# A change to a kernel

A Trainium2 kernel in raw Bass. Each change is traced through the code before it is run; then its result is given, and at the end why.

## The inputs

From the reference program:

~~~python
kernel_name = 'mk_seq_postln_d1_jaxref_r8_e1e9b4'
~~~

The reference program's inputs, by name, type and shape:

~~~text
L0_attn_hidden_states: float32 [4, 1024, 256]
L0_attn_wq: float32 [256, 256]
L0_attn_wk: float32 [256, 64]
L0_attn_wv: float32 [256, 64]
L0_attn_wo: float32 [256, 256]
L0_ffn_gate_w: int32 [1024, 256]
L0_ffn_gate_scale: float32 [1024]
L0_ffn_up_w: int32 [1024, 256]
L0_ffn_up_scale: float32 [1024]
L0_ffn_down_w: int32 [256, 1024]
L0_ffn_down_scale: float32 [256]
~~~

## The kernel

This version passes the check below. Parts that the changes do not touch are left out, as marked.

~~~python
from contextlib import ExitStack
import concourse.bass as bass
from concourse import mybir
B, S, E = 4, 1024, 256
T = B * S
H, HKV, D = 16, 4, 16
G = H // HKV
I = 1024
ZERO_POINT = 128.0
EPS = 1e-5
P = 128
CH = 512
KE = E // P
KI = I // P
HALF = D // 2
PAIRS = B * HKV // 2
UNITS = 2
QH = S // CH
KT = S // P
COMBOS = 3
GROUPS = 2
GROUP = P // GROUPS
ROWS = COMBOS * D
Q_LOADS = 16 * GROUPS * 2
K_LOADS = 16 * GROUPS
K_COMBOS = ((0, 1), (2,))
SHIFT = 2
SHIFTS = 16 * GROUPS * SHIFT
QT = CH // P
MAXES = G * QT * QH
RING = MAXES + 1
BANKS = 3
EARLY = 5
MIXED = (0, 2, 4, 6)
PER = UNITS * G * S // P
HALVES = UNITS * QH
STORES = 16 * (G + 1)
QK = 3
PARTS = (2, 4, 7)
LAG = 2
TT = CH // P
fp32 = mybir.dt.float32
f32r = mybir.dt.float32r
i32 = mybir.dt.int32
ALU = mybir.AluOpType
ACT = mybir.ActivationFunctionType
AX = mybir.AxisListType
def layer(nc, x, xT, wq, wk, wv, wo, gate_w, gate_scale, up_w, up_scale, down_w, down_scale,
          cos, sin_q, cos_k, sin_k, identity, out):
    ctx = ExitStack()
    with ctx:
        def sb(name, shape, dt=fp32, scope=ctx):
            return scope.enter_context(nc.sbuf_tensor(name, shape, dt))
        def sem(name):
            return ctx.enter_context(nc.semaphore(name))
        q_parts = nc.dram_tensor("q_parts", (B * H, 2, D, S), fp32).ap()
        k_parts = nc.dram_tensor("k_parts", (B, COMBOS * D, HKV, S + CH), fp32).ap()
        sums_d = nc.dram_tensor("sums_d", (UNITS * G, S), fp32).ap()
        inv_d = nc.dram_tensor("inv_d", (UNITS * G, S), fp32).ap()
        v_all = sb("v_all", [P, B * HKV, KT, 2 * D])
        attn = sb("attn", [P, PAIRS, S])
        wo_sb = sb("wo_sb", [P, KE, E])
        wo_h, wo_l = sb("wo_h", [P, KE, E], f32r), sb("wo_l", [P, KE, E], f32r)
# ... lines 64 to 101 left out
        k_max = [sb(f"k_max{s}", [P, S + CH], f32r, two) for s in range(UNITS)]
# ... lines 103 to 126 left out
        pair_bank = [ctx.enter_context(nc.psum_tensor(f"pair_bank{c}", [P, 2, CH], fp32)) for c in range(2)]
        ring_bank = [ctx.enter_context(nc.psum_tensor(f"ring_bank{c}", [P, CH], fp32)) for c in range(BANKS)]
        pv_bank = ctx.enter_context(nc.psum_tensor("pv_bank", [P, CH], fp32))
# ... lines 130 to 139 left out
        q_loaded = [sem(f"q_loaded{k}") for k in range(HALVES)]
        kmax_loaded = [sem(f"kmax_loaded{s}") for s in range(UNITS)]
        kv_loaded = [sem(f"kv_loaded{s}") for s in range(UNITS)]
        shift_loaded = [sem(f"shift_loaded{k}") for k in range(HALVES)]
        scores_ready, probs_ready, pv_done = sem("scores_ready"), sem("probs_ready"), sem("pv_done")
        above_ready = sem("above_ready")
        ring_ready, ring_used, row_max_ready = sem("ring_ready"), sem("ring_used"), sem("row_max_ready")
        shift_h_ready = sem("shift_h_ready")
        pv_copied = sem("pv_copied")
        attn_stored = [sem(f"attn_stored{c}") for c in range(QH)]
        sums_loaded, inv_ready, inv_stored, inv_loaded, norm_done = (sem(n) for n in ("sums_loaded", "inv_ready", "inv_stored", "inv_loaded", "norm_done"))
        raw_loaded, w_cast, w_high, w_split = sem("raw_loaded"), sem("w_cast"), sem("w_high"), sem("w_split")
        low_ready, low_loaded, any_low_ready, use_low_ready = sem("low_ready"), sem("low_loaded"), sem("any_low_ready"), sem("use_low_ready")
        wo_h_ready, wo_split, attn_h_ready = sem("wo_h_ready"), sem("wo_split"), sem("attn_h_ready")
        attn_in_ready, res_loaded = sem("attn_in_ready"), [sem(f"res_loaded{c}") for c in range(2)]
        wo_ready, res_added, stats_ready, mv_ready = sem("wo_ready"), sem("res_added"), sem("stats_ready"), sem("mv_ready")
        offset_ready, offset2_ready = sem("offset_ready"), sem("offset2_ready")
        eps_added, rstd_ready, x1_ready = sem("eps_added"), sem("rstd_ready"), sem("x1_ready")
# ... lines 158 to 164 left out
        out_v = out.rearrange("(c t p) e -> c p t e", p=P, t=TT)
        def paired(half, t, r):
            return half < 2 or (r == 0 and t in MIXED)
        def blocks(half, t):
            return [(r, (2 if paired(half, t, r) else 0) if i == 0 else 1) for i in range(2) for r in range(GROUPS)]
        by_act, places, splits = [], {}, {}
        def place(key, act):
            places[key] = len(by_act)
            by_act.append(act)
        for n in range(-2, HALVES * PAIRS):
            for t in range(KT):
                for e in range(4):
                    if n > -2 and t == 1 and e == 1 and n + 1 < HALVES * PAIRS:
                        place((n + 1, "split"), False)
                    if n + 2 < HALVES * PAIRS:
                        place((n + 2, 4 * t + e), blocks(n + 2, t)[e][1] == 2)
        def taken(pos):
            part = by_act[:pos + 1]
            return (above_ready, sum(part)) if by_act[pos] else (ring_used, len(part) - sum(part))
        def taken_through(key):
            pos = places[key]
            return ring_used, pos + 1 - sum(by_act[:pos + 1])
        last_reader = {}
        for (half, e), pos in places.items():
            if e != "split" and by_act[pos]:
                last_reader[taken(pos)[1]] = taken(places[half, e + GROUPS])
        def max_pair(t):
            return t % QT, t // QT
        def stores(slot):
            return 16 * (2 if slot % QK < 2 else COMBOS)
        def each(n, body):
            for i in range(n):
                body(i, i == 0, i == n - 1)
        block = ctx.enter_context(nc.Block())
        @block.sync
        def _(sp):
            def load_q(pair, k):
                s, qh = k // QH, k % QH
                for r in range(GROUPS):
                    head = (UNITS * pair + s) * G + 2 * r
                    src = q_parts[head:head + 2, :, :, qh * CH:(qh + 1) * CH]
                    row = r * GROUP
                    sp.dma_start(q_sb[k][row:row + 2 * D].bitcast(fp32), src.rearrange("j c r t -> (c r) j t")).then_inc(q_loaded[k], 16)
                    sp.dma_start(q_sb[k][row + 2 * D:row + ROWS].bitcast(fp32), src[:, 0].rearrange("j r t -> r j t")).then_inc(q_loaded[k], 16)
            def load_k(dst, pair, s, done):
                width = S + CH if dst is k_max else S
                for r in range(GROUPS):
                    head = UNITS * pair + s
                    src = k_parts[head // HKV, :, head % HKV, 0:width]
                    sp.dma_start(dst[s][r * GROUP:r * GROUP + ROWS].bitcast(fp32), src).then_inc(done[s], 16)
            def load_kv(pair, s):
                load_k(k_sb, pair, s, kv_loaded)
            def load_x(b, c):
                sp.dma_start(x_in[c][:], xT_v[:, :, bass.ds(b * S + c * CH, CH)]).then_inc(x_loaded[c], 16)
# ... lines 219 to 227 left out
            def projections(b, first, last):
# ... lines 229 to 254 left out
                store_gap(b)
            def store_k(part, b, cols, buf, done):
                for combo in K_COMBOS[part]:
                    dst = k_parts[b, combo * D:(combo + 1) * D, :, cols].rearrange("r h t -> (r h) t")
                    sp.dma_start(dst, buf[0:HKV * D, :].bitcast(fp32)).then_inc(done, 16)
            def store_gap(b):
                for part, buf, ready in ((0, gap_h, gap_h_ready), (1, gap_l, gap_l_ready)):
                    sp.wait_ge(ready, b + 1)
                    store_k(part, b, slice(S, S + CH), buf, gap_stored)
# ... lines 264 to 268 left out
            def store_pv(pair, k):
                s, qh = k // QH, k % QH
                cols = slice(qh * CH, (qh + 1) * CH)
                sp.wait_ge(pv_copied, HALVES * pair + k + 1)
                for j in range(G):
                    rows = slice(s * 64 + j * D, s * 64 + (j + 1) * D)
                    sp.dma_start(attn[rows, pair, cols], pv_sb[qh][32 * j:32 * j + D, :]).then_inc(attn_stored[qh], 16)
                sp.dma_start(sums_d[s * G:(s + 1) * G, cols], pv_sb[qh][D::2 * D, :]).then_inc(attn_stored[qh], 16)
            def load_sums(pair):
                for c in range(QH):
                    sp.wait_ge(attn_stored[c], 2 * STORES * pair + 2 * STORES)
                sp.dma_start(sums[:], sums_d.rearrange("h (i u) -> (h i) u", u=PER)).then_inc(sums_loaded, 16)
            def spread_inverses(pair):
                sp.wait_ge(inv_ready, pair + 1)
                if not (isinstance(pair, int) and pair == 0):
                    sp.wait_ge(norm_done, pair)
                sp.dma_start(inv_d.rearrange("h (i u) -> (h i) u", u=PER), inv_sums[:]).then_inc(inv_stored, 16)
                sp.wait_ge(inv_stored, 16 * pair + 16)
                for h in range(UNITS * G):
                    sp.dma_start(inv_rows[h * D:(h + 1) * D, :], inv_d[h:h + 1].broadcast_to([D, S])).then_inc(inv_loaded, 16)
            def load_shift(pair, k, split):
                sp.wait_ge(*split)
                for r in range(GROUPS):
                    heads = G // GROUPS * QT
                    for o in range(SHIFT):
                        row = r * GROUP + ROWS + o
                        dst = q_sb[k][row:row + 1].rearrange("o j (q p) -> o (j q) p", p=P)
                        sp.dma_start(dst.bitcast(fp32), shift[k % 2][r * heads:(r + 1) * heads, o, :].bitcast(fp32)).then_inc(shift_loaded[k], 16)
            load_shift(0, 0, taken_through((0, "split")))
            def attention(p, first, last):
                for k in range(HALVES):
                    n = HALVES * p + k
                    if not (first and k == 0):
                        if not last or k == 0:
                            sp.wait_ge(scores_ready, 16 * n)
                    if k == 0:
                        load_q(p, HALVES - 1)
                    elif not last:
                        load_q(p + 1, k - 1)
                    if k == 0:
                        if not last:
                            sp.wait_ge(*taken_through((n + 1, MAXES - 1)))
                            load_k(k_max, p + 1, 0, kmax_loaded)
                        if not first:
                            sp.wait_ge(pv_done, 8 * n)
                        load_kv(p, 1)
                    if k == QH and not last:
                        sp.wait_ge(pv_done, 8 * n)
                        load_kv(p + 1, 0)
                        sp.wait_ge(*taken_through((n + 1, MAXES - 1)))
                        load_k(k_max, p + 1, 1, kmax_loaded)
                    if k == 1 and not first:
                        sp.wait_ge(sums_loaded, 16 * p)
                    if not first or k > 0:
                        store_pv(p - 1 if k == 0 else p, (k - 1) % HALVES)
                    if k == 0 and not first:
                        load_sums(p - 1)
                    if k == QH and last:
                        sp.wait_ge(w_split, 6)
                        for c in range(2):
                            sp.dma_start(x_res[c][:], x_v[c]).then_inc(res_loaded[c], 16)
                    if k == 1 and not first:
                        spread_inverses(p - 1)
                    if k == HALVES - 1 and last:
                        sp.wait_ge(low_ready, 3)
                        sp.dma_start(low_row[:].rearrange("o (p n) -> o p n", n=3), low_max[:]).then_inc(low_loaded, 16)
                    if k < HALVES - 1:
                        load_shift(p, k + 1, taken_through((n + 1, "split")))
                    elif not last:
                        load_shift(p + 1, 0, taken_through((n + 1, "split")))
            each(PAIRS, attention)
            store_pv(PAIRS - 1, HALVES - 1)
            load_sums(PAIRS - 1)
            spread_inverses(PAIRS - 1)
            def store_y(m, c, count):
                sp.wait_ge(y_ready, count)
                sp.dma_start(out_v[m], y[c][:]).then_inc(out_stored[c], 16)
            def ffn(b, first, last):
                for c in range(2):
                    m = 2 * b + c
                    if not last:
                        sp.wait_ge(x1_ready, TT * m + TT)
                        sp.dma_start(x_res[c][:], x_v[m + 2]).then_inc(res_loaded[c], 16)
                    if not first:
                        store_y(m - 2, c, TT * (m - 1))
# ... lines 354 to 359 left out
        def _(pool):
# ... lines 361 to 363 left out
            for s in range(UNITS):
                for r in range(GROUPS):
                    upper = slice(r * GROUP + GROUP // 2, (r + 1) * GROUP)
                    pool.memset(k_sb[s][upper].bitcast(fp32), -1.0).then_inc(memsets, 1)
                    pool.memset(k_max[s][upper].bitcast(fp32), 0.0).then_inc(memsets, 1)
            for k in range(HALVES):
                for r in range(GROUPS):
                    upper = slice(r * GROUP + GROUP // 2, (r + 1) * GROUP)
                    pool.memset(q_sb[k][upper].bitcast(fp32), 0.0).then_inc(memsets, 1)
            pool.wait_ge(memsets, 18)
            def low_part(n, slot, j, guard):
                rows = P if j < 2 else HKV * D
                if guard is not None:
                    pool.wait_ge(*guard)
                pool.wait_ge(hi_ready, n + 1)
                src = rotated[j] if j < 2 else rotated_k[slot // QK]
                pool.tensor_tensor(low[slot][0:rows], src[0:rows], high[slot][0:rows].bitcast(fp32), ALU.subtract).then_inc(lo_ready[j], 1)
            def projections(b, first, last):
                for c in range(2):
                    for j in range(QK):
# ... lines 384 to 392 left out
                        pool.tensor_tensor(dst[0:rows], by_cos[slot % 2][0:rows], by_sin[slot % 2][0:rows],
                                           ALU.add if j else ALU.subtract).then_inc(rot_ready, 1)
                        if j == 0 and c:
                            low_part(n - 1, QK - 1, QK - 1, None if first else (stored[QK - 1], stores(QK - 1) * b))
# ... lines 397 to 408 left out
            for n, (w, w_h, w_l) in enumerate(((gate_w, gate_h, gate_l), (up_w, up_h, up_l), (down_w, down_h, down_l))):
                flat_h, flat_l = (t[:].rearrange("p k n -> p (k n)") for t in (w_h, w_l))
                rows = w.shape[0] // 2
                for half in range(2):
# ... lines 413 to 419 left out
                    if i:
                        pool.wait_ge(w_split, i)
                    pool.tensor_scalar(w_f[:], w_raw[:], -ZERO_POINT, None, ALU.add).then_inc(w_cast, 1)
                    pool.wait_ge(w_cast, i + 1)
                    pool.tensor_copy(flat_h[:, cols], w_f[:]).then_inc(w_high, 1)
# ... lines 425 to 430 left out
            def normalize_last(c):
                pool.wait_ge(attn_stored[c], 2 * STORES * PAIRS)
                pool.wait_ge(inv_loaded, 16 * UNITS * G * PAIRS)
                part = attn[:, PAIRS - 1, c * CH:(c + 1) * CH]
                pool.tensor_tensor(part, part, inv_rows[:, c * CH:(c + 1) * CH], ALU.mult).then_inc(norm_done, 1)
            def normalize(p, first, last):
                for c in range(QH):
                    pool.wait_ge(attn_stored[c], 2 * STORES * p + 2 * STORES)
                pool.wait_ge(inv_loaded, 16 * UNITS * G * (p + 1))
                pool.tensor_tensor(attn[:, p, :], attn[:, p, :], inv_rows[:], ALU.mult).then_inc(norm_done, 1)
            def bring_attn(m, c, k):
                if m > 1:
                    pool.wait_ge(wo_ready, 2 * m - 2)
                src = attn[:, 2 * (m // 2) + k, c * CH:(c + 1) * CH]
                pool.wait_ge(norm_done, min(2 * (m // 2) + 2, PAIRS) + (1 if m >= 2 * B - 2 else 0))
                pool.tensor_copy(attn_h[c][:, k, :], src).then_inc(attn_h_ready, 1)
                pool.wait_ge(attn_h_ready, 2 * m + k + 1)
                pool.tensor_tensor(attn_l[c][:, k, :], src, attn_h[c][:, k, :].bitcast(fp32), ALU.subtract).then_inc(attn_in_ready, 1)
            def rsqrt(m, ve, r, mm, off, added, done, used, off_done):
                pool.wait_ge(added, 2 * m + 2)
                if m:
                    pool.wait_ge(used, TT * m)
                pool.tensor_tensor(r[:], ve[:], neg_half[:], ALU.pow).then_inc(done, 1)
                pool.wait_ge(done, m + 1)
                pool.tensor_tensor(off[:], mm[:], r[:], ALU.mult).then_inc(off_done, 1)
            def rsqrt1(m):
                rsqrt(m, var_eps, rstd, minus_mean, offset, eps_added, rstd_ready, x1_ready, offset_ready)
            def rsqrt2(m):
                rsqrt(m, var_eps2, rstd2, minus_mean2, offset2, eps2_added, rstd2_ready, y_ready, offset2_ready)
# ... lines 460 to 486 left out
        def _(dve):
# ... lines 488 to 515 left out
            def key_gap(b):
                dve.wait_ge(rot_ready, 2 * QK * (b + 1))
                if b:
                    dve.wait_ge(gap_stored, 16 * COMBOS * b)
                dve.tensor_tensor(gap[:], rotated_k[0][0:HKV * D], rotated_k[1][0:HKV * D], ALU.subtract).then_inc(gap_ready, 1)
                dve.wait_ge(gap_h_ready, b + 1)
                dve.tensor_tensor(gap_l[:], gap[:], gap_h[:].bitcast(fp32), ALU.subtract).then_inc(gap_l_ready, 1)
# ... lines 523 to 526 left out
            dve.wait_ge(cleared, 2)
            def entry(key):
                dve.wait_ge(ring_ready, places[key] + 1)
                return ring_bank[places[key] % BANKS]
            def take_max(half, e):
                t = e // 4
                r, kind = blocks(half, t)[e % 4]
                if kind == 2:
                    return
                bank = entry((half, e))
                qt, i = max_pair(t)
                col = ((GROUPS * r + i) * QT + qt) * QH + kind
                if paired(half, t, r):
                    sem_above, count = taken(places[half, e - GROUPS])
                    dve.wait_ge(sem_above, count)
                    buf = above[(count - 1) % 2]
                    dve.tensor_tensor_reduce(out=buf[:], in0=bank[:], in1=buf[:], scale=1.0, scalar=-3.0e38, op0=ALU.add, op1=ALU.max,
                                             accum_out=block_max[half % 2][:, col:col + 1]).then_inc(ring_used, 1)
                else:
                    dve.reduce_max(block_max[half % 2][:, col:col + 1], bank[:], axis=AX.X).then_inc(ring_used, 1)
            def row_maxima(half):
                dve.wait_ge(*taken_through((half, MAXES - 1)))
                dve.tensor_reduce(row_max[half % 2][:], block_max[half % 2][:].rearrange("p (r k) -> p r k", k=QH), AX.X, ALU.max).then_inc(row_max_ready, 1)
            def split_shift(bank, half, index, guard):
                if guard is not None:
                    dve.wait_ge(*guard)
                dve.tensor_copy(shift[half % 2][:, 0, :], bank[0:G * QT, 0:P]).then_inc(shift_h_ready, 1)
                dve.wait_ge(shift_h_ready, index + 1)
                dve.tensor_tensor(shift[half % 2][:, 1, :], bank[0:G * QT, 0:P], shift[half % 2][:, 0, :].bitcast(fp32), ALU.subtract).then_inc(ring_used, 1)
            for half in range(2):
                for e in range(MAXES):
                    if (half, e) == (1, EARLY):
                        split_shift(entry((0, "split")), 0, 0, None)
                    take_max(half, e)
                row_maxima(half)
            def attention(p, first, last):
                for k in range(HALVES):
                    n = HALVES * p + k
                    more = not (last and k >= HALVES - 2)
                    nxt = not (last and k == HALVES - 1)
                    if more:
                        for e in range(EARLY):
                            take_max(n + 2, e)
                    if nxt:
                        guard = None if first and k == 0 else (shift_loaded[(k - 1) % HALVES], SHIFTS * (p + (1 if k else 0)))
                        split_shift(entry((n + 1, "split")), k + 1, n + 1, guard)
                    if k == 1 and not first:
                        invert(p - 1, p)
                    if more:
                        for e in range(EARLY, MAXES):
                            take_max(n + 2, e)
                        row_maxima(n + 2)
            def invert(pair, done):
                dve.wait_ge(sums_loaded, 16 * done)
                if not (isinstance(done, int) and done == 1):
                    dve.wait_ge(inv_stored, 16 * (done - 1))
                dve.reciprocal(inv_sums[:], sums[:]).then_inc(inv_ready, 1)
            each(PAIRS, attention)
            dve.wait_ge(w_split, 6)
            for n, w_l in enumerate((gate_l, up_l, down_l)):
                dve.tensor_reduce(low_max[:, n:n + 1], w_l[:].bitcast(fp32), AX.XY, ALU.max, apply_absolute_value=True).then_inc(low_ready, 1)
            dve.wait_ge(weights_loaded, 16 * 5)
            def bn_stats(src, st, ready):
                for t in range(TT):
                    dve.bn_stats(st[:, t, :], src[:, t, :]).then_inc(ready, 1)
            def bn_aggregate(m, st, st_ready, mv, ready, ve, mm, used, added):
                dve.wait_ge(st_ready, TT * m + TT)
                dve.memset(wait_carrier[:], 0.0)
                for t in range(TT):
                    dve.bn_aggr(mv[:, t, :], st[:, t, :]).then_inc(ready, 1)
                dve.wait_ge(ready, TT * m + TT)
                if m:
                    dve.wait_ge(used, m)
                dve.tensor_scalar(mm[:], mv[:, :, 0], -1.0, None, ALU.mult).then_inc(added, 1)
                dve.tensor_scalar(ve[:], mv[:, :, 1], EPS, None, ALU.add).then_inc(added, 1)
            def add_residual(m, c):
                dve.wait_ge(res_loaded[c], 8 * (m - c) + 16)
                for h in range(2):
                    dve.wait_ge(wo_ready, 2 * m + h + 1)
                    part = x_res[c][:, 2 * h:2 * h + 2, :].rearrange("p t e -> p (t e)")
                    dve.tensor_tensor(part, ring_bank[h][:], part, ALU.add).then_inc(res_added, 1)
            def norm1_stats(m, c):
                dve.wait_ge(res_added, 2 * m + 2)
                bn_stats(x_res[c], stats, stats_ready)
            def norm1_aggregate(m):
                bn_aggregate(m, stats, stats_ready, mean_var, mv_ready, var_eps, minus_mean, offset_ready, eps_added)
            def split_x1T(m, c):
                for k in range(KE):
                    dve.wait_ge(x1T_h_ready, 2 * m + k + 1)
                    dve.tensor_tensor(x1T_l[c][:, k, :], ring_bank[k][:], x1T_h[c][:, k, :].bitcast(fp32), ALU.subtract).then_inc(x1T_l_ready, 1)
            def scale_down(m, c, fresh, count):
                if not fresh:
                    dve.wait_ge(out_stored[c], count)
                for t in range(TT):
                    dve.wait_ge(down_ready, 2 * m + t // 2 + 1)
                    dve.tensor_tensor(y[c][:, t, :], sum_bank[t // 2][:, (t % 2) * E:(t % 2 + 1) * E], down_s[:], ALU.mult).then_inc(scaled, 1)
            def add_x1(m, c):
                flat = y[c][:].rearrange("p t e -> p (t e)")
                dve.wait_ge(scaled, TT * m + TT)
                dve.tensor_tensor(flat, flat, x1[c][:].rearrange("p t e -> p (t e)"), ALU.add).then_inc(sum_ready, 1)
            def norm2_stats(m, c):
                dve.wait_ge(sum_ready, m + 1)
                bn_stats(y[c], stats2, stats2_ready)
            def norm2_aggregate(m):
                bn_aggregate(m, stats2, stats2_ready, mean_var2, mv2_ready, var_eps2, minus_mean2, offset2_ready, eps2_added)
# ... lines 632 to 636 left out
            dve.wait_ge(any_low_ready, 1)
            dve.tensor_scalar(use_low[:], any_low[:], 0.0, None, ALU.is_gt).then_inc(use_low_ready, 1)
            dve.wait_ge(offset_ready, 1)
            for t in range(TT):
# ... lines 641 to 679 left out
        def _(act):
            def projections(b, first, last):
                for c in range(2):
                    for j in range(QK):
# ... lines 684 to 687 left out
                        if not first:
                            act.wait_ge(stored[slot], stores(slot) * b)
                        src = rotated[j] if j < 2 else rotated_k[c]
                        act.activation(high[slot][0:rows], src[0:rows], ACT.Copy).then_inc(hi_ready, 1)
                        if j == 1 and c == 0 and not first:
# ... lines 693 to 698 left out
            def gap_high(b):
                act.wait_ge(gap_ready, b + 1)
                if b:
                    act.wait_ge(gap_stored, 16 * COMBOS * b)
                act.activation(gap_h[:], gap[:], ACT.Copy).then_inc(gap_h_ready, 1)
            each(B, projections)
            gap_high(B - 1)
            def difference(half, t):
                for e in range(2):
                    r, kind = blocks(half, t)[e]
                    if kind == 2:
                        key = (half, 4 * t + e)
                        act.wait_ge(ring_ready, places[key] + 1)
                        count = taken(places[key])[1]
                        if count > 2:
                            act.wait_ge(*last_reader[count - 2])
                        act.activation(above[(count - 1) % 2][:], ring_bank[places[key] % BANKS][:], ACT.Relu).then_inc(above_ready, 1)
            for half in range(2):
                for t in range(KT):
                    difference(half, t)
            def split_x1T(m, c):
                for k in range(KE):
                    act.wait_ge(x1T_ready, 2 * m + k + 1)
                    act.activation(x1T_h[c][:, k, :], ring_bank[k][:], ACT.Copy).then_inc(x1T_h_ready, 1)
            def copy_pv(n, k, guard):
                act.wait_ge(pv_done, 8 * n + 8)
                if guard is not None:
                    act.wait_ge(*guard)
                act.activation(pv_sb[k % QH][:], pv_bank[:], ACT.Copy).then_inc(pv_copied, 1)
            def attention(p, first, last):
                for k in range(HALVES):
                    n = HALVES * p + k
                    for t in range(KT):
                        g = KT * n + t
                        if n + 2 < HALVES * PAIRS:
                            difference(n + 2, t)
                        for pr in range(2):
                            act.wait_ge(scores_ready, 2 * g + pr + 1)
                            if pr == 0 and not (first and k == 0 and t < 2):
                                act.wait_ge(pv_done, g - 1)
                            act.activation(probs[t % 2][:, 2 * pr:2 * pr + 2, :], pair_bank[pr][:], ACT.Exp, scale=D ** -0.5).then_inc(probs_ready, 1)
                        if t == 0 and not (first and k == 0):
                            prev = (k - 1) % HALVES
                            guard = None if first and k < 3 else (attn_stored[prev % QH], 2 * STORES * p + (STORES * ((k - 1) // QH) if k else -STORES))
                            copy_pv(n - 1, prev, guard)
            def apply_norm(m, src, dst, r, off, ready, done):
                act.wait_ge(ready, m + 1)
                for t in range(TT):
                    act.activation(dst[:, t, :], src[:, t, :], ACT.Identity, bias=off[:, t:t + 1], scale=r[:, t:t + 1]).then_inc(done, 1)
            def norm1_apply(m, c):
                if m > 1:
                    act.wait_ge(sum_ready, m - 1)
                apply_norm(m, x_res[c], x1[c], rstd, offset, offset_ready, x1_ready)
            def norm2_apply(m, c):
                apply_norm(m, y[c], y[c], rstd2, offset2, offset2_ready, y_ready)
            each(PAIRS, attention)
            act.wait_ge(weights_loaded, 16 * 5)
            act.activation(table_carrier[:], neg_half[:, 0:1], ACT.Silu)
            copy_pv(HALVES * PAIRS - 1, HALVES - 1, (attn_stored[(HALVES - 1) % QH], 2 * STORES * PAIRS - STORES))
            def hid_high(n, it):
                act.wait_ge(hid_ready, n + 1)
                act.activation(hid_h[:, it, :], hid[it % 2][:], ACT.Copy).then_inc(hid_h_ready, 1)
# ... lines 761 to 782 left out
        def _(pe):
            pe.wait_ge(proj_loaded, 16 * 3)
            def projections(b, first, last):
                for c in range(2):
                    pe.wait_ge(x_loaded[c], 16 * b + 16)
                    for j in range(QK):
                        if not first:
                            pe.wait_ge(parts_ready, PARTS[-1] * (2 * b + c - 2) + (PARTS[1] if j < 2 else PARTS[2]))
                        dst = pair_bank[c][:, j, :] if j < 2 else ring_bank[c][0:HKV * D, :]
                        w = wq_sb[:, :, j * P:(j + 1) * P] if j < 2 else wk_sb[:]
# ... lines 793 to 797 left out
                    for t in range(TT):
                        for k in range(KE):
                            ins = pe.matmul(sum_bank[c][:, t * HKV * D:(t + 1) * HKV * D], x_in[c][:, k, t * P:(t + 1) * P], wv_sb[:, k, :],
                                            start=(k == 0), stop=(k == KE - 1))
                    ins.then_inc(proj_ready, 1)
            each(B, projections)
# ... lines 804 to 807 left out
            def free_bank(key):
                pos = places[key]
                if pos >= BANKS:
                    pe.wait_ge(*taken(pos - BANKS))
                return ring_bank[pos % BANKS]
            def max_block(half, e):
                bank = free_bank((half, e))
                k, t = half % HALVES, e // 4
                qt, i = max_pair(t)
                r, kind = blocks(half, t)[e % 4]
                rows = slice(r * GROUP, (r + 1) * GROUP)
                pe.matmul(bank[:], q_sb[k][rows, i, qt * P:(qt + 1) * P], k_max[k // QH][rows, kind * CH:(kind + 1) * CH],
                          start=True, stop=True).then_inc(ring_ready, 1)
            def transpose_max(half):
                pe.wait_ge(row_max_ready, half + 1)
                bank = free_bank((half, "split"))
                pe.transpose(bank[0:G * QT, 0:P], row_max[half % 2][:], ident[:]).then_inc(ring_ready, 1)
            for k in range(2):
                pe.wait_ge(q_loaded[k], Q_LOADS)
                if k == 0:
                    pe.wait_ge(kmax_loaded[0], K_LOADS)
                for e in range(MAXES):
                    if (k, e) == (1, EARLY):
                        transpose_max(0)
                    max_block(k, e)
            def pv(g, n, k, t, first_use):
                head = 2 * (n // HALVES) + k // QH
                if t == 0 and not first_use:
                    pe.wait_ge(pv_copied, n)
                for j in range(G):
                    ins = pe.matmul(pv_bank[32 * j:32 * j + 2 * D, :], v_all[:, head, t, :], probs[t % 2][:, 2 * (j % 2) + j // 2, :],
                                    start=(t == 0), stop=(t == KT - 1))
                ins.then_inc(pv_done, 1)
            def project_part(m, c, h, first, count):
                terms = [(t, v, w, k) for t in (0, 1) for v, w in ((attn_h, wo_h), (attn_l, wo_h), (attn_h, wo_l)) for k in range(KE)]
                for q in range(first, first + count):
                    t, v, w, k = terms[q]
                    ins = pe.matmul(ring_bank[h][:, t * E:(t + 1) * E], v[c][:, k, (2 * h + t) * P:(2 * h + t + 1) * P], w[:, k, :],
                                    start=(q % 6 == 0), stop=(q % 6 == 5))
                if first + count == len(terms):
                    ins.then_inc(wo_ready, 1)
            def project_out(m, c):
                pe.wait_ge(attn_in_ready, 2 * m + 2)
                for h in range(2):
                    pe.wait_ge(x1T_l_ready, 2 * m - 1 + h)
                    project_part(m, c, h, 0, 12)
            def transpose_x1(m, c):
                pe.wait_ge(x1_ready, TT * m + TT)
                for k in range(KE):
                    for t in range(TT):
                        ins = pe.transpose(ring_bank[k][:, t * P:(t + 1) * P], x1[c][:, t, k * P:(k + 1) * P], ident[:])
                    ins.then_inc(x1T_ready, 1)
            def transpose_first(k):
                pe.wait_ge(x1_ready, TT)
                if k:
                    pe.wait_ge(x1T_l_ready, k)
                for t in range(TT):
                    ins = pe.transpose(ring_bank[2][:, t * P:(t + 1) * P], x1[0][:, t, k * P:(k + 1) * P], ident[:])
                ins.then_inc(x1T_ready, 1)
            def attention(p, first, last):
                for k in range(HALVES):
                    n = HALVES * p + k
                    s = k // QH
                    more = not (last and k >= HALVES - 2)
                    nxt = not (last and k == HALVES - 1)
                    x = (k + 2) % HALVES
                    for t in range(KT):
                        g = KT * n + t
                        if t == 0:
                            pe.wait_ge(shift_loaded[k], SHIFTS * p + SHIFTS)
                            if k % QH == 0:
                                pe.wait_ge(kv_loaded[s], K_LOADS * (p + 1))
                        if t == 0 and more:
                            pe.wait_ge(q_loaded[x], Q_LOADS * p + (Q_LOADS if k < 2 else 2 * Q_LOADS))
                            if k % QH == 0:
                                pe.wait_ge(kmax_loaded[x // QH], K_LOADS * p + (K_LOADS if k < 2 else 2 * K_LOADS))
                        def scores(pr):
                            if not (first and k == 0 and t == 0):
                                pe.wait_ge(probs_ready, 2 * g + pr - 1)
                            for r in range(GROUPS):
                                rows = slice(r * GROUP, (r + 1) * GROUP)
                                ins = pe.matmul(pair_bank[pr][:, r, :], k_sb[s][rows, t * P:(t + 1) * P], q_sb[k][rows, pr, :],
                                                start=True, stop=True)
                            ins.then_inc(scores_ready, 1)
                        def maxima(i):
                            if more:
                                max_block(n + 2, 4 * t + i)
                        maxima(0)
                        scores(0)
                        if t == 1 and nxt:
                            transpose_max(n + 1)
                        maxima(1)
                        scores(1)
                        maxima(2)
                        if t in MIXED:
                            maxima(3)
                        if not (first and k == 0 and t == 0):
                            pe.wait_ge(probs_ready, 2 * g)
                            if t:
                                pv(g - 1, n, k, t - 1, first and k == 0)
                            else:
                                pv(g - 1, n - 1, (k - 1) % HALVES, KT - 1, True)
                        if t not in MIXED:
                            maxima(3)
                        if last and k >= QH:
                            if k == QH and t == 0:
                                pe.wait_ge(wo_split, 1)
                                pe.wait_ge(attn_in_ready, 4)
                            if k == QH and t == 2:
                                pe.wait_ge(*taken_through((HALVES * PAIRS - 1, "split")))
                            if k == HALVES - 1 and t % 3 == 0 and t < 6:
                                pe.wait_ge(res_added, t // 3 + 1)
                            first_t = 2 if k == QH else 0
                            if first_t <= t < first_t + 6:
                                project_part(k - QH, k - QH, (t - first_t) // 3, 4 * ((t - first_t) % 3), 4)
                            if k == HALVES - 1 and t in (4, 6):
                                transpose_first((t - 4) // 2)
            each(PAIRS, attention)
            last_g = KT * HALVES * PAIRS - 1
            pe.wait_ge(w_split, 6)
            def feed_forward(low_weights):
                def gate_up(m, c, it, fresh):
                    if not fresh:
                        pe.wait_ge(hid_ready, KI * m + it - 1)
                    for u, (w_h, w_l) in enumerate(((gate_h, gate_l), (up_h, up_l))):
                        terms = [(w_h, x1T_h), (w_h, x1T_l)] + ([(w_l, x1T_h)] if low_weights else [])
                        terms = [(w, v, k) for w, v in terms for k in range(KE)]
                        for q, (w, v, k) in enumerate(terms):
                            ins = pe.matmul(pair_bank[it % 2][:, u, :], w[:, k, it * P:(it + 1) * P], v[c][:, k, :], start=(q == 0), stop=(q == len(terms) - 1))
                    ins.then_inc(gu_ready, 1)
                def down(m, k):
                    pe.wait_ge(hid_l_ready, KI * m + k + 1)
                    terms = [(hid_h, down_h), (hid_l, down_h)] + ([(hid_h, down_l)] if low_weights else [])
                    for t in range(TT):
                        for q, (v, w) in enumerate(terms):
                            ins = pe.matmul(sum_bank[t // 2][:, (t % 2) * E:(t % 2 + 1) * E], v[:, k, t * P:(t + 1) * P], w[:, k, :],
                                            start=(k == 0 and t % 2 == 0 and q == 0), stop=(k == KI - 1 and t % 2 == 1 and q == len(terms) - 1),
                                            skip_group_check=True)
                        if k == KI - 1 and t % 2:
                            ins.then_inc(down_ready, 1)
                def ffn(b, first, last):
                    for c in range(2):
                        m = 2 * b + c
                        pe.wait_ge(x1T_l_ready, 2 * m + 2)
                        for it in range(KI):
                            gate_up(m, c, it, first and c == 0 and it < 2)
                            if it < LAG:
                                if m:
                                    down(m - 1, KI - LAG + it)
                                if m and it == LAG - 1 and not (last and c == 1):
                                    project_out(m + 1, 1 - c)
                                continue
                            if it == LAG:
                                if first and c == 0:
                                    pe.wait_ge(pv_copied, HALVES * PAIRS)
                                else:
                                    pe.wait_ge(scaled, TT * m)
                            down(m, it - LAG)
                            if it == 5 and not (last and c == 1):
                                transpose_x1(m + 1, 1 - c)
                    if last:
                        for k in range(KI - LAG, KI):
                            down(2 * B - 1, k)
                pe.wait_ge(probs_ready, 2 * last_g + 2)
                pv(last_g, HALVES * PAIRS - 1, HALVES - 1, KT - 1, True)
                each(B, ffn)
            pe.wait_ge(use_low_ready, 1)
# ... lines 975 to 977 left out
            with pe.Else():
                feed_forward(False)
def rope_tables(np):
    inv = (1.0 / np.float32(10000.0) ** (np.arange(0, D, 2, dtype=np.float32) / np.float32(D))).astype(np.float32)
    angle = np.arange(S, dtype=np.float32)[:, None] * inv[None, :]
    return np.cos(angle).T.astype(np.float32), np.sin(angle).T.astype(np.float32)
def kernel(**inputs):
    import numpy as np
# ... lines 986 to 991 left out
    arrays = {
# ... lines 993 to 1004 left out
        "cos": np.tile(cos, (P // HALF, 1)),
        "sin_q": np.tile(sin, (P // HALF, 1)),
        "cos_k": np.tile(np.repeat(cos, HKV, axis=0), (2, 1)),
# ... lines 1008 to 1012 left out
    args = [nc.dram_tensor(n, v.shape, mybir.dt.from_np(v.dtype), kind="ExternalInput").ap() for n, v in arrays.items()]
    out = nc.dram_tensor("out", (T, E), fp32, kind="ExternalOutput").ap()
# ... lines 1015 to 1018 left out
~~~

## The check

Each version is built for the chip and then run in the instruction-level simulator with its race detector on. The run must end, and the outputs must be finite and agree with the reference within bounds. A version can fail by a data race, a semaphore race, a deadlock, NaN or inf, wrong values, a read of memory that it has not written, or a refusal by the build. The simulator fills memory that was never written with NaN and refuses most reads of bytes that still belong to an earlier tile.

## Change 1, to the kernel above

~~~diff
--- before.py
+++ after.py
@@ -30,7 +30,8 @@
 MAXES = G * QT * QH
 RING = MAXES + 1
 BANKS = 3
-EARLY = 5
+LEAD = 12
+SPLIT_AT = 5
 MIXED = (0, 2, 4, 6)
 PER = UNITS * G * S // P
 HALVES = UNITS * QH
@@ -171,13 +172,19 @@
         def place(key, act):
             places[key] = len(by_act)
             by_act.append(act)
-        for n in range(-2, HALVES * PAIRS):
-            for t in range(KT):
-                for e in range(4):
-                    if n > -2 and t == 1 and e == 1 and n + 1 < HALVES * PAIRS:
-                        place((n + 1, "split"), False)
-                    if n + 2 < HALVES * PAIRS:
-                        place((n + 2, 4 * t + e), blocks(n + 2, t)[e][1] == 2)
+        def maxima_at(g):
+            half, t = divmod(g + LEAD, KT)
+            return (half, t) if half < HALVES * PAIRS else None
+        def split_at(g):
+            n, t = divmod(g, KT)
+            return n + 1 if t == SPLIT_AT and 0 <= n + 1 < HALVES * PAIRS else None
+        for g in range(-LEAD, HALVES * PAIRS * KT):
+            for e in range(4):
+                if e == 1 and split_at(g) is not None:
+                    place((split_at(g), "split"), False)
+                if maxima_at(g):
+                    half, t = maxima_at(g)
+                    place((half, 4 * t + e), blocks(half, t)[e][1] == 2)
         def taken(pos):
             part = by_act[:pos + 1]
             return (above_ready, sum(part)) if by_act[pos] else (ring_used, len(part) - sum(part))
@@ -306,17 +313,12 @@
                     elif not last:
                         load_q(p + 1, k - 1)
                     if k == 0:
-                        if not last:
-                            sp.wait_ge(*taken_through((n + 1, MAXES - 1)))
-                            load_k(k_max, p + 1, 0, kmax_loaded)
                         if not first:
                             sp.wait_ge(pv_done, 8 * n)
                         load_kv(p, 1)
                     if k == QH and not last:
                         sp.wait_ge(pv_done, 8 * n)
                         load_kv(p + 1, 0)
-                        sp.wait_ge(*taken_through((n + 1, MAXES - 1)))
-                        load_k(k_max, p + 1, 1, kmax_loaded)
                     if k == 1 and not first:
                         sp.wait_ge(sums_loaded, 16 * p)
                     if not first or k > 0:
@@ -325,6 +327,7 @@
                         load_sums(p - 1)
                     if k == QH and last:
                         sp.wait_ge(w_split, 6)
+                        sp.wait_ge(*taken_through((HALVES * PAIRS - 1, MAXES - 1)))
                         for c in range(2):
                             sp.dma_start(x_res[c][:], x_v[c]).then_inc(res_loaded[c], 16)
                     if k == 1 and not first:
@@ -332,6 +335,9 @@
                     if k == HALVES - 1 and last:
                         sp.wait_ge(low_ready, 3)
                         sp.dma_start(low_row[:].rearrange("o (p n) -> o p n", n=3), low_max[:]).then_inc(low_loaded, 16)
+                    if k % QH == 0 and not last:
+                        sp.wait_ge(*taken_through((n + 1, MAXES - 1)))
+                        load_k(k_max, p + 1, k // QH, kmax_loaded)
                     if k < HALVES - 1:
                         load_shift(p, k + 1, taken_through((n + 1, "split")))
                     elif not last:
@@ -553,29 +559,26 @@
                 dve.tensor_copy(shift[half % 2][:, 0, :], bank[0:G * QT, 0:P]).then_inc(shift_h_ready, 1)
                 dve.wait_ge(shift_h_ready, index + 1)
                 dve.tensor_tensor(shift[half % 2][:, 1, :], bank[0:G * QT, 0:P], shift[half % 2][:, 0, :].bitcast(fp32), ALU.subtract).then_inc(ring_used, 1)
-            for half in range(2):
-                for e in range(MAXES):
-                    if (half, e) == (1, EARLY):
-                        split_shift(entry((0, "split")), 0, 0, None)
-                    take_max(half, e)
-                row_maxima(half)
+            def maxima(g):
+                for e in range(4):
+                    if e == 1 and split_at(g) is not None:
+                        half = split_at(g)
+                        guard = None if half < 2 else (shift_loaded[(half - 2) % HALVES], SHIFTS * ((half - 2) // HALVES + 1))
+                        split_shift(entry((half, "split")), half % HALVES, half, guard)
+                    if maxima_at(g):
+                        half, t = maxima_at(g)
+                        take_max(half, 4 * t + e)
+                if maxima_at(g) and maxima_at(g)[1] == KT - 1:
+                    row_maxima(maxima_at(g)[0])
+            for g in range(-LEAD, 0):
+                maxima(g)
             def attention(p, first, last):
                 for k in range(HALVES):
                     n = HALVES * p + k
-                    more = not (last and k >= HALVES - 2)
-                    nxt = not (last and k == HALVES - 1)
-                    if more:
-                        for e in range(EARLY):
-                            take_max(n + 2, e)
-                    if nxt:
-                        guard = None if first and k == 0 else (shift_loaded[(k - 1) % HALVES], SHIFTS * (p + (1 if k else 0)))
-                        split_shift(entry((n + 1, "split")), k + 1, n + 1, guard)
-                    if k == 1 and not first:
-                        invert(p - 1, p)
-                    if more:
-                        for e in range(EARLY, MAXES):
-                            take_max(n + 2, e)
-                        row_maxima(n + 2)
+                    for t in range(KT):
+                        maxima(KT * n + t)
+                        if t == 1 and k == 1 and not first:
+                            invert(p - 1, p)
             def invert(pair, done):
                 dve.wait_ge(sums_loaded, 16 * done)
                 if not (isinstance(done, int) and done == 1):
@@ -713,9 +716,8 @@
                         if count > 2:
                             act.wait_ge(*last_reader[count - 2])
                         act.activation(above[(count - 1) % 2][:], ring_bank[places[key] % BANKS][:], ACT.Relu).then_inc(above_ready, 1)
-            for half in range(2):
-                for t in range(KT):
-                    difference(half, t)
+            for g in range(-LEAD, 0):
+                difference(*maxima_at(g))
             def split_x1T(m, c):
                 for k in range(KE):
                     act.wait_ge(x1T_ready, 2 * m + k + 1)
@@ -730,8 +732,8 @@
                     n = HALVES * p + k
                     for t in range(KT):
                         g = KT * n + t
-                        if n + 2 < HALVES * PAIRS:
-                            difference(n + 2, t)
+                        if maxima_at(g):
+                            difference(*maxima_at(g))
                         for pr in range(2):
                             act.wait_ge(scores_ready, 2 * g + pr + 1)
                             if pr == 0 and not (first and k == 0 and t < 2):
@@ -822,14 +824,19 @@
                 pe.wait_ge(row_max_ready, half + 1)
                 bank = free_bank((half, "split"))
                 pe.transpose(bank[0:G * QT, 0:P], row_max[half % 2][:], ident[:]).then_inc(ring_ready, 1)
-            for k in range(2):
-                pe.wait_ge(q_loaded[k], Q_LOADS)
-                if k == 0:
-                    pe.wait_ge(kmax_loaded[0], K_LOADS)
-                for e in range(MAXES):
-                    if (k, e) == (1, EARLY):
-                        transpose_max(0)
-                    max_block(k, e)
+            def max_loaded(half):
+                k = half % HALVES
+                pe.wait_ge(q_loaded[k], Q_LOADS * (half // HALVES + 1))
+                if k % QH == 0:
+                    pe.wait_ge(kmax_loaded[k // QH], K_LOADS * (half // HALVES + 1))
+            for g in range(-LEAD, 0):
+                half, t = maxima_at(g)
+                if t == 0:
+                    max_loaded(half)
+                for e in range(4):
+                    if e == 1 and split_at(g) is not None:
+                        transpose_max(split_at(g))
+                    max_block(half, 4 * t + e)
             def pv(g, n, k, t, first_use):
                 head = 2 * (n // HALVES) + k // QH
                 if t == 0 and not first_use:
@@ -868,19 +875,15 @@
                 for k in range(HALVES):
                     n = HALVES * p + k
                     s = k // QH
-                    more = not (last and k >= HALVES - 2)
-                    nxt = not (last and k == HALVES - 1)
-                    x = (k + 2) % HALVES
                     for t in range(KT):
                         g = KT * n + t
                         if t == 0:
                             pe.wait_ge(shift_loaded[k], SHIFTS * p + SHIFTS)
                             if k % QH == 0:
                                 pe.wait_ge(kv_loaded[s], K_LOADS * (p + 1))
-                        if t == 0 and more:
-                            pe.wait_ge(q_loaded[x], Q_LOADS * p + (Q_LOADS if k < 2 else 2 * Q_LOADS))
-                            if k % QH == 0:
-                                pe.wait_ge(kmax_loaded[x // QH], K_LOADS * p + (K_LOADS if k < 2 else 2 * K_LOADS))
+                        later = maxima_at(g)
+                        if later and later[1] == 0:
+                            max_loaded(later[0])
                         def scores(pr):
                             if not (first and k == 0 and t == 0):
                                 pe.wait_ge(probs_ready, 2 * g + pr - 1)
@@ -890,12 +893,12 @@
                                                 start=True, stop=True)
                             ins.then_inc(scores_ready, 1)
                         def maxima(i):
-                            if more:
-                                max_block(n + 2, 4 * t + i)
+                            if later:
+                                max_block(later[0], 4 * later[1] + i)
                         maxima(0)
                         scores(0)
-                        if t == 1 and nxt:
-                            transpose_max(n + 1)
+                        if split_at(g) is not None:
+                            transpose_max(split_at(g))
                         maxima(1)
                         scores(1)
                         maxima(2)
@@ -913,15 +916,13 @@
                             if k == QH and t == 0:
                                 pe.wait_ge(wo_split, 1)
                                 pe.wait_ge(attn_in_ready, 4)
-                            if k == QH and t == 2:
+                            if k == QH and t == SPLIT_AT + 1:
                                 pe.wait_ge(*taken_through((HALVES * PAIRS - 1, "split")))
-                            if k == HALVES - 1 and t % 3 == 0 and t < 6:
-                                pe.wait_ge(res_added, t // 3 + 1)
-                            first_t = 2 if k == QH else 0
-                            if first_t <= t < first_t + 6:
-                                project_part(k - QH, k - QH, (t - first_t) // 3, 4 * ((t - first_t) % 3), 4)
-                            if k == HALVES - 1 and t in (4, 6):
-                                transpose_first((t - 4) // 2)
+                            part = g - (KT * (HALVES * PAIRS - 2) + SPLIT_AT + 1)
+                            if 0 <= part < 6:
+                                project_part(0, 0, part // 3, 4 * (part % 3), 4)
+                            if k == HALVES - 1 and t >= KT - KE:
+                                transpose_first(t - (KT - KE))
             each(PAIRS, attention)
             last_g = KT * HALVES * PAIRS - 1
             pe.wait_ge(w_split, 6)
@@ -954,7 +955,7 @@
                             if it < LAG:
                                 if m:
                                     down(m - 1, KI - LAG + it)
-                                if m and it == LAG - 1 and not (last and c == 1):
+                                if it == LAG - 1 and not (last and c == 1):
                                     project_out(m + 1, 1 - c)
                                 continue
                             if it == LAG:
~~~

### Trace

1. Hunks, in order.
   - Constants: `EARLY` goes; `LEAD = 12` and `SPLIT_AT = 5` come.
   - Placement: `places`/`by_act` are built by step g through `maxima_at` and `split_at`.
   - SP: the `k_max` reloads move later in each half, and a wait is added before the `x_res` loads.
   - DVE: `maxima(g)` replaces the per-half loops; `invert` sits at t = 1 of k = 1.
   - ACT: `difference(*maxima_at(g))`.
   - PE prelude: `max_loaded`, and a loop over g from -12 to -1.
   - PE attention: `later`, the split at t = 5, and the first output projection (m = 0) moved to start at `SPLIT_AT + 1`; the m = 1 projection and its `res_added` waits go; `transpose_first` moves to t = 6, 7.
   - PE ffn: `project_out(m + 1, ...)` now also runs for m = 0.

2. Numbers. MAXES = 4·4·2 = 32, KT = 8, HALVES = 4, PAIRS = 8, so there are 32 halves and 256 steps. `maxima_at(-12)` = (0,0), (-4) = (1,0), (-1) = (1,3), (0) = (1,4), (4) = (2,0), (243) = (31,7), (244) = None. `split_at(-3)` uses divmod(-3, 8) = (-1, 5), so it gives half 0; `split_at(5)` = 1; `split_at(245)` = 31; `split_at(253)` = None. Every half h has its last maxima at g = 8h-5 and its split at 8h-3, so maxima precede the split.

3. Do PE, DVE and ACT follow `places`? The table puts the split before entry e = 1. The PE prelude calls `transpose_max` before `max_block` at e == 1; in attention it issues `maxima(0)`, `scores(0)`, the split, `maxima(1)`. DVE `maxima(g)` does the same, and also takes split 31 at g = 245, where no maxima remain. ACT calls `difference` by g. Ring positions, `ring_ready`, `ring_used` and `above_ready` counts therefore agree.

4. Can the three-bank ring lock up? At g = 5, with the split at position q, `free_bank` waits for q-3, entry e = 2 of step 4, a DVE entry. `transpose_max(1)` waits `row_max_ready` 2, given by `row_maxima(1)` at g = 3. `maxima(1)` waits for q-2; `maxima(2)` waits for q-1, entry e = 0 of step 5; `maxima(3)` waits for the split itself. Half 2 has no ACT entry at t = 1, so all these are DVE's. For half 2 and later, the split's DVE guard is the shift DMA of half-2, a whole half earlier. No cycle.

5. New overlap: half 1, t = 4..7, now runs in g = 0..3 and has two ACT entries per step. ACT's entry e = 1 needs PE's `maxima(1)`, which follows `scores(0)`. That needs `probs_ready` 2g-1, an exp of step g-1, ahead of ACT's `difference(g)`. The `last_reader[count - 2]` waits name DVE readers e = 2 and 3 of step g-1, whose matmuls PE has issued by then. At odd g, `maxima(3)` follows a wait on `probs_ready` 2g, also step g-1. It closes.

6. The shift guard. The old form for half n+1 was `shift_loaded[(k-1) % HALVES]` with p + (1 if k else 0). New, half 4: index 2 % 4 = 2, count 2//4+1 = 1; the old form at n = 3 (p = 0, k = 3) gives index 2, count 1. Half 5: index 3, count 1; old at p = 1, k = 0: index 3, count 1. Half 1: None in both. `split_shift` uses `half % 2` only, so `half % HALVES` is harmless.

7. Are `k_max` and `q_sb` overwritten too early or loaded too late? `k_max[0]` for pair p+1 is loaded after `taken_through((4p+1, 31))`, maxima ending at g = 32p+3, and first read by half 4p+4 at g = 32p+20. `k_max[1]` is loaded after half 4p+3 (g = 32p+19) and first read at 32p+36. `load_q(p+1, k-1)` follows `scores_ready` 16n, and PE issues that half's maxima before its scores; its reader begins at g = 32p+8k+12, behind `max_loaded` with Q_LOADS·(half//4+1). For half 2, `max_loaded` waits `kmax_loaded[1]` at K_LOADS; that initial load is in left-out lines, and the old code read the same operand earlier relative to scores.

8. Does the SP order block? At k = 0 SP stops for g = 32p+3 after issuing the q, kv, pv and sums work. PE reaches that step on `shift_loaded[0]`, issued one half earlier, and `kv_loaded[0]`. `load_shift(p, 1)` then waits for g = 32p+5 and is needed at 32p+8. At k = 1, `spread_inverses` needs `invert`, issued by DVE at t = 1, ahead of the split at t = 5. `invert` needs `load_sums(p - 1)`, issued at k = 0 before the new wait. No loop.

9. `row_max[h % 2]` is rewritten at g = 8(h+2)-5, while DVE's split of h, which waited for the transpose's `ring_ready`, came at 8h-3. That orders PE's read before the rewrite. `load_shift` writes q rows 48 and 49 of each 64-row group only after the split, hence after that half's maxima.

10. Tail. At n = 30, t = 0 PE waits `attn_in_ready` 4 and `wo_split` at the old place, but now maxima of half 31 (t = 5..7) follow it. Could Pool need those? The printed `bring_attn` for m = 0, 1 needs `norm_done` 2. SP work up to `spread_inverses(6)` is issued at n = 29 and needs nothing after g = 237. The Pool order is partly left out; no printed line of `bring_attn` for m = 0, 1 needs a later step.
   SP's x_res wait needs g = 243. PE gets there on `shift_loaded[2]`, issued at k = 1. That wait also covers any reuse of maxima storage by `x_res`.

11. Projection m = 0. `part` runs 0..5 for g = 246..251. The wait on split 31 stands at t = 6 of n = 30, g = 246, ahead of part 0. ACT's last entry is read by a DVE entry included in that count, so all ring banks are free. Parts 0..2 fill `ring_bank[0]`, 3..5 `ring_bank[1]`, with `start` at q = 0 and 6. The second start clears the bank's written bits, but the first column group has already ended; the Trainium skill's PSUM page says only bits, not data, are cleared.

12. `transpose_first` at t = 6 waits `x1_ready` 4. `wo_ready` reaches 2 at t = 3. If ACT applied the first norm after its loop, this would hang; DVE has `dve.wait_ge(offset_ready, 1)` and a `TT` loop after `use_low`, so the first norm appears to be DVE's. Its earlier inputs, `low_row` and `any_low_ready`, need SP at k = 3, which needs `pv_copied` 31 at t = 0. `ring_bank[2]` is free.

13. Removed `res_added` waits. `project_out(1, 1)` overwrites `ring_bank[0]` and `[1]` in ffn. It waits `x1T_l_ready` ≥ 1 and 2; those follow x1 of m = 0, whose statistics waited for `res_added` 2. Ordered. `attn_in_ready` 4 is already met.

14. Could DVE or Pool want the m = 1 projection before x1T of m = 0 exists? In the old code `wo_ready` 4 came at t = 5 of n = 31, after `transpose_first(0)` at t = 4 had waited for `x1_ready`, so x1 of m = 0 never depended on it. The order between the split of x1T and `add_residual(1, 1)` is in left-out lines. From m = 1 on, the same ffn position already serves `project_out(m + 1)`.

15. Weighing. No fault appears in printed lines. The riskiest new access is `project_out(1, 1)` overwriting banks that DVE reads for m = 0, closed by `pe.wait_ge(x1T_l_ready, 2 * m - 1 + h)`. The remaining risk is a hang from hidden DVE or Pool order at the tail. The forecast is a pass.

Verdict before the run: it passes the check (chance of passing: 82 in 100).

### Result

The version passed the check.

## Why change 1 passed

A near version failed with a data race:

~~~text
RaceCondition: Single-core race (core 0)
WRITE(x_res0) without proper synchronization with prior op WRITE(above0) which is DVE instruction #1184, but this WRITE is only synchronized with DVE instructions through #1182. The current op is SDMA packets on HWDGE queue of SP (qSPDynamicHW) engines 0,1,2,3,4,5,6,7,8,9,10,11,12,13,14,15 (#624 on engine 0).
[cut]
~~~

From that version to this one:

~~~diff
--- before.py
+++ after.py
@@ -32,5 +32,5 @@
 BANKS = 3
 LEAD = 12
-SPLIT_AT = 4
+SPLIT_AT = 5
 MIXED = (0, 2, 4, 6)
 PER = UNITS * G * S // P
@@ -328,4 +328,5 @@
                     if k == QH and last:
                         sp.wait_ge(w_split, 6)
+                        sp.wait_ge(*taken_through((HALVES * PAIRS - 1, MAXES - 1)))
                         for c in range(2):
                             sp.dma_start(x_res[c][:], x_v[c]).then_inc(res_loaded[c], 16)
~~~

The change moves the last maxima block from g = 239 to g = 243, so half 31, t = 4..7, now runs in g = 240..243, where SP loads `x_res`. The message pairs `x_res0` with `above0`; the allocation is left out, and likely the two share bytes. DVE writes `above` through `out=buf[:]`.

SP's printed progress there is `pv_copied` 30. That copy follows PE's `pv` at g = 240, whose preceding `maxima(2)` had waited for entry e = 3 of g = 239, and `maxima(3)` only for ACT's e = 0. DVE's e = 1 and e = 2 of g = 240 stay uncovered. The paired e = 2 at t = 4 is the last write of `above0` (ACT count 151, buffer 0). This fits "through #1182" against #1184, though the ids' mapping is likely, not printed.

The added `sp.wait_ge(*taken_through((HALVES * PAIRS - 1, MAXES - 1)))` covers every DVE entry through g = 243 before the DMA. The other differing line, `SPLIT_AT`, moves half 31's split from g = 244 to g = 245 and changes no ring wait of g = 239 or 240, so by the printed lines it does not bear on this race. In the kernel before the change half 31 ended at g = 239; PE's own ring waits had already covered its `above` writes when `pv_copied` reached 30. The rule, from the message: a write must be ordered after the prior writer of the same bytes.

The trace in hindsight. The forecast was right. Step 10 decided it: the x_res wait "needs g = 243" and "covers any reuse of maxima storage by `x_res`". It left the sharing as a possibility and did not work out why the older waits fall short; step 15 then ranked `project_out(1, 1)` as riskier. Steps 10, 12 and 14 rested partly on left-out lines: the Pool order, "the first norm appears to be DVE's" and the `add_residual(1, 1)` order. On the path that ran, the pass settles in the simulator the doubts about a tail hang and about the bank overwrite; a chip was not run.

To carry over. When a change moves a loop's last trips later, check each DMA into storage that may be shared with that loop's scratch buffers: recount whether its existing waits still reach the last writer.
